# A change to a kernel

A Trainium2 kernel in raw Bass. Each change is traced through the code before it is run; then its result is given, and at the end why.

## The inputs

The reference program's inputs, by name, type and shape:

~~~text
x: float32 [2, 1024, 256]
ctx_1024: float32 [2, 77, 256]
mask_BxS2_bk0: bool [2, 77]
g_xattn: float32 [1]
g_ffn: float32 [1]
L0_xattn_W: float32 [256, 256]
L0_xattn_b: float32 [256]
L0_ffn_w_router: float32 [256, 8]
L0_ffn_fc1_w: float32 [8, 256, 512]
L0_ffn_fc2_w: float32 [8, 256, 256]
L0_ffn_gate_w: float32 [256, 512]
L0_ffn_up_w: float32 [256, 512]
L0_ffn_down_w: float32 [512, 256]
~~~

## The kernel

This version passes the check below. Parts that the changes do not touch are left out, as marked.

~~~python
import concourse.bass as bass
from concourse import mybir
from contextlib import ExitStack
F32 = mybir.dt.float32
F32R = mybir.dt.float32r
BF16 = mybir.dt.bfloat16
U16 = mybir.dt.uint16
I32 = mybir.dt.int32
U8 = mybir.dt.uint8
ALU = mybir.AluOpType
ACT = mybir.ActivationFunctionType
X = mybir.AxisListType.X
P = 128
B, S, D = 2, 1024, 256
J = 77
E, I = 8, 256
F = 512
TOK = B * S
NT = TOK // P
TB = S // P
NG = 8
# ... lines 22 to 29 left out
REGION = TOK + P
PAD_ROW = E * REGION
ROW = D + 8
F0, F1, F2, F3 = (D // 2 + i for i in range(4))
N_TILES = (2 * TOK + E * (P - 1)) // P
NOWHERE = 1.0e6
BIG = 1.0e30
EPS = 1e-5
SCH = 6
WCH = 3 * E
CHUNKS = SCH + WCH
SLOTS = 4
LOADS = 8
# ... lines 43 to 53 stand in the diff
    halves = rows.rearrange("s (h c) -> (s h) c", h=2)
    parts = nc.dram_tensor("parts", [2 * TOK, D], F32).ap()
    x_v = x.rearrange("b (p t) d -> b p t d", t=TB)
    out_v = out.rearrange("b (p t) d -> b p t d", t=TB)
    parts_v = parts.rearrange("(k g p t) d -> k g p t d", k=2, g=NS, t=ST)
    with ExitStack() as ctx:
        here = [16640]
        def at_byte(name, shape, dt, byte):
            return nc.alloc_sbuf_tensor_at(name, shape, dt, offset=byte)
        def sb(name, shape, dt=F32):
            n = 1
            for d in shape[1:]:
                n *= d
            n *= 2 if dt in (BF16, U16) else 1 if dt is U8 else 4
            h = at_byte(name, shape, dt, here[0])
            here[0] += (n + 31) // 32 * 32
            return h
        def sem(name):
            return ctx.enter_context(nc.semaphore(name))
# ... lines 73 to 86 left out
        xt = at_byte("xt", [P, LOADS, K, P], F32, hrows_at)
        xinfo = at_byte("xinfo", [P, LOADS, 4], F32, hrows_at + LOADS * 1024)
# ... lines 89 to 97 left out
        sw_raw = at_byte("sw_raw", [P, SCH, 512], F32, sw_at + SCH * 2048)
        ew_raw = at_byte("ew_raw", [P, WCH, 512], F32, ew_lo_at)
        a1 = ew_hi_at + 12 * 2048
        xn = [at_byte(f"xn{i}", [P, GT, D], F32, a1 + 2048 * i) for i in range(2)]
        xt_hi = [at_byte(f"xt_hi{i}", [P, K, GN], F32R, a1 + 4096 + 2048 * i) for i in range(2)]
        xt_lo = [at_byte(f"xt_lo{i}", [P, K, GN], F32R, act_lo_at + 2048 * i) for i in range(2)]
        xp = [at_byte(f"xp{i}", [P, K, GN], F32, a1 + 8192 + 2048 * i) for i in range(2)]
        wt = at_byte("wt", [P, K, D], F32, a1 + 12288)
        wt_hi = at_byte("wt_hi", [P, K, D], F32R, act_hi_at)
        wt_lo = at_byte("wt_lo", [P, K, D], F32R, act_hi_at + 2048)
        y_raw = at_byte("y_raw", [J, B, D], F32, a1 + 14336)
        y_lo = at_byte("y_lo", [J, B, D], F32R, a1 + 14336)
        y_hi = at_byte("y_hi", [J, B, D], F32R, ew_hi_at + 6 * 2048)
        yT = at_byte("yT", [P, K, B * J], F32, a1 + 16384)
        yp = at_byte("yp", [P, K, B * J], F32, a1 + 17664)
        a2 = a1 + 18944
        s_in = [at_byte(f"s_in{i}", [P, GT, J], F32, a2 + 640 * i) for i in range(2)]
        eT_hi = [at_byte(f"eT_hi{i}", [J, GN], F32R, a2 + 1280 + 1024 * i) for i in range(2)]
        eT_lo = [at_byte(f"eT_lo{i}", [J, GN], F32R, ew_hi_at + 7 * 2048 + 1024 * i) for i in range(2)]
        mbias = at_byte("mbias", [P, B, J], F32, a2 + 3328)
        mrow = at_byte("mrow", [P, B, J], U8, a2 + 3968)
        a3 = ew_hi_at + 8 * 2048
        lgx = at_byte("lgx", [P, HT, 2 * E], F32, a3)
        lg = at_byte("lg", [P, HT, E], F32, a3 + 512)
        qa = at_byte("qa", [P, HT, E], F32, a3 + 768)
# ... lines 123 to 130 stand in the diff
        low_buf = at_byte("low_buf", [P, NT, D], F32, ew_hi_at)
        high_buf = at_byte("high_buf", [P, NT, D], F32, ew_hi_at + 16384)
        ident = sb("ident", [P, P])
        ones = sb("ones", [P, P], BF16)
        before = sb("before", [P, P], BF16)
        sm = sb("sm", [P, SMALL])
        bcol = sm[:, 2:2 + K]
# ... lines 138 to 155 left out
        s_inv = sb("s_inv", [P, NT])
        pick = sb("pick", [P, NT, E], BF16)
        mx = sb("mx", [P, 2, NT])
        idx = sb("idx", [P, 2, NT])
        wsm = sb("wsm", [P, 4, NT])
        slotf = sb("slotf", [P, 2, HT])
        slot = sb("slot", [P, NH, 2, HT], I32)
# ... lines 163 to 173 stand in the diff
        t_exp = sb("t_exp", [P, N_TILES])
        t_expm = sb("t_expm", [P, N_TILES])
        t_w = sb("t_w", [P, N_TILES], I32)
        t_off = sb("t_off", [P, N_TILES], I32)
        t_offf = sb("t_offf", [P, N_TILES])
        dst_tmp = sb("dst_tmp", [P, N_TILES])
        dst = sb("dst", [P, N_TILES], I32)
        w_t = sb("w_t", [P, N_TILES])
        pad_rows = sb("pad_rows", [P, ROW])
        assert here[0] <= 229376, here[0]
        bank = [ctx.enter_context(nc.psum_tensor(f"bank{i}", [P, 512], F32)) for i in range(8)]
        GU = ((bank[0], bank[1]), (bank[2], bank[3]))
        BD = ((bank[4], bank[7]), (bank[5], bank[6]), (bank[4], bank[7]), (bank[5], bank[6]))
        BP = (bank[1], bank[7])
# ... lines 188 to 195 stand in the diff
        x_in = [sem(f"x_in{g}") for g in range(NG)]
        small_in, wt_in, yT_in, y_in, mask_in = (sem(n) for n in ("small_in", "wt_in", "yT_in", "y_in", "mask_in"))
        chunk_in = [sem(f"chunk_in{i}") for i in range(CHUNKS // 2)]
        tile_in = [sem(f"tile_in{i}") for i in range(LOADS)]
        info_in = [sem(f"info_in{i}") for i in range(LOADS)]
        part_out = [sem(f"part_out{i}") for i in range(SLOTS)]
        low_in = [sem(f"low_in{g}") for g in range(NS)]
        high_in = [sem(f"high_in{g}") for g in range(NS)]
        def after(eng, name, value):
            if not (isinstance(value, int) and value <= 0):
                eng.wait_ge(s[name], value)
        def bc_mid(ap, n):
            return ap.unsqueeze(1).broadcast_to([ap.shape[0], n, ap.shape[1]])
        def bc_last(ap, n):
            return ap.unsqueeze(2).broadcast_to([ap.shape[0], ap.shape[1], n])
        def at(t3, i):
            return t3[:, bass.ds(i, 1), :].rearrange("p a d -> p (a d)")
        def batch_of(g):
            return g // (NG // B)
        def chunk_bufs(i):
            c = ORDER[i]
# ... lines 217 to 231 stand in the diff
            def load_x(g):
                b, t = g // (NG // B), GT * (g % (NG // B))
                sp.dma_start(acc[:, GT * g:GT * g + GT, :], x_v[b, :, t:t + GT, :]).then_inc(x_in[g], 16)
            sp.dma_start(acc[0:P // 2, 0:GT, :], x_v[0, 0:P // 2, 0:GT, :]).then_inc(x_in[0], 16)
            load_x(1)
            sp.dma_start(sm[:], small).then_inc(small_in, 16)
            sp.dma_start(mrow[:], mask).then_inc(mask_in, 16)
# ... lines 239 to 241 left out
            for i in range(0, CHUNKS, 2):
                c = ORDER[i]
                to = sw_raw[:, c:c + 2, :] if c < SCH else ew_raw[:, c - SCH:c - SCH + 2, :]
                sp.dma_start(to, chunks[c:c + 2].rearrange("c p n -> p c n")).then_inc(chunk_in[i // 2], 16)
            after(sp, "const_r", 7)
            sp.dma_start(rows[PAD_ROW:PAD_ROW + P, :], pad_rows[:].bitcast(U16)).then_inc(s["pads"], 16)
            after(sp, "tb", 2)
            for e in range(E):
                c = sp.value_load(cnti[0:1, 0, e:e + 1], min_val=0, max_val=TOK)
                sp.dma_start(rows[bass.ds(c + e * REGION, P), :], pad_rows[:].bitcast(U16)).then_inc(s["pads"], 16)
            after(sp, "pads", 16 * (E + 1))
            after(sp, "tiles_known", 3)
            off = []
            for t in range(0, N_TILES, 8):
                off += nc.values_load_multi_w_load_instructions(
                    t_off[0:1, t:min(t + 8, N_TILES)], engines=(mybir.EngineType.SP,), min_val=0, max_val=2 * PAD_ROW,
                    skip_runtime_bounds_check_because="t_off is a row of the table or PAD_ROW, by construction")[1]
            after(sp, "scattered", 16 * 2 * NT)
            for t in range(N_TILES):
# ... lines 261 to 267 left out
            for part, landed, buf in ((0, low_in, low_buf), (1, high_in, high_buf)):
                least = (TOK if part == 0 else 2 * TOK) // P // SLOTS
                n = [sp.value_load(turns_n[0:1, part, p:p + 1], min_val=16 * least, max_val=16 * N_TILES)
# ... lines 271 to 282 left out
            after(sp, "dn_added", TOK // P)
            sp.dma_start(out_v[B - 1, :, TB - 2:TB, :], acc[:, NT - 2:NT, :]).then_inc(s["outs"], 16)
            for p in range(SLOTS):
                sp.wait_ge(part_out[p], 16 * ((N_TILES + SLOTS - 1 - p) // SLOTS))
            after(sp, "outs", 16 * (NS + 1))
        @block.gpsimd
        def _(pool):
# ... lines 290 to 296 left out
            def rstd(which, sl, ve, mv, nm, rs):
                n = sl.stop - sl.start
                pool.tensor_scalar(ve[:, sl], mv[:, sl, 1], EPS, None, ALU.add).then_inc(s["pre" + which], 1)
                pool.tensor_scalar(nm[:, sl], mv[:, sl, 0], -1.0, None, ALU.mult).then_inc(s["pre" + which], 1)
# ... lines 301 to 303 left out
            def rstd_first(g0, g1):
                pool.wait_ge(s["mean1"], g1)
                rstd("1", slice(GT * g0, GT * g1), ve1, mv1, nm1, rs1).then_inc(s["rstd1"], g1 - g0)
            def norm_first(g):
                after(pool, "rstd1", g + 1)
                after(pool, "xt_ps", g - 1)
                for j in range(GT):
                    i = GT * g + j
                    pool.tensor_scalar(xn[g % 2][:, j, :], acc[:, i, :], nm1[:, i:i + 1], rs1[:, i:i + 1],
                                       ALU.add, ALU.mult).then_inc(s["xn_ready"], 1)
            def rstd_second(g):
                pool.wait_ge(s["mean2"], g + 1)
                sl = slice(GT * g, GT * g + GT)
                rstd("2", sl, ve2, mv2, nm2, rs2).then_inc(s["pow2"], 1)
                pool.wait_ge(s["pow2"], g + 1)
                pool.tensor_tensor(out=nb2[:, sl], in0=nm2[:, sl], in1=rs2[:, sl], op=ALU.mult).then_inc(s["rstd2"], 1)
# ... lines 320 to 324 left out
                .then_inc(s["rstd1"], 1)
            rstd_first(1, 2)
            pool.memset(ones[:], 1.0).then_inc(s["const_c"], 1)
            norm_first(1)
            rstd_first(2, 3)
            def constants():
                pool.wait_ge(s["const_c"], 1)
# ... lines 332 to 338 stand in the diff
                pool.iota(hrows[:, 0:NT, F0].rearrange("p (g t) -> p g t", g=NS), pattern=[[SN, NS], [1, ST]], base=0,
                          channel_multiplier=ST, allow_small_or_imprecise_dtypes=True).then_inc(s["const_r"], 1)
                pool.memset(hrows[:, 0:NT, ROW - 4:ROW], 0.0).then_inc(s["const_r"], 1)
                pool.memset(pad_rows[:, 0:F0], 0.0).then_inc(s["const_r"], 1)
                pool.memset(pad_rows[:, F0:F1], NOWHERE).then_inc(s["const_r"], 1)
                pool.memset(pad_rows[:, F1:ROW], 0.0).then_inc(s["const_r"], 3)
            def weight_fields(h):
                sl = slice(HT * h, HT * h + HT)
                after(pool, "tg_half", 2)
                after(pool, "w_tanh", h + 1)
                pool.tensor_scalar(hrows[:, sl, F2], wsm[:, 3, sl], tgh[:, 0:1], tgh[:, 0:1], ALU.mult, ALU.add)\
                    .then_inc(s["fields"], 1)
                pool.tensor_scalar(hrows[:, sl, F3], wsm[:, 3, sl], tgh[:, 1:2], None, ALU.mult)\
                    .then_inc(s["fields"], 1)
            def scatter(h, n0, n1):
                if n0 == 0:
                    after(pool, "fields", 2 * (h + 1))
                    after(pool, "low_expert", h + 1)
                    after(pool, "const_r", 7)
                    after(pool, "slots", h + 1)
                for n in range(n0, n1):
                    k, i = n % 2, n // 2
                    after(pool, "h_planes", 2 * ((HT * h + i) // GT + 1))
                    pool.indirect_dma_start(
# ... lines 363 to 368 stand in the diff
                    norm_first(t + 2)
                if 0 <= t - 2:
                    rstd_second(t - 2)
                if t + 3 < NG:
                    rstd_first(t + 3, t + 4)
                if t == 0:
                    constants()
                for i in range(done, done + chunks_at(t - 1)):
                    cut_lo(pool, i)
# ... lines 378 to 399 stand in the diff
                after(pool, "y_sb", t + 1)
                pool.indirect_dma_start(
                    out=parts, out_offset=bass.IndirectOffsetOnAxis(ap=dst[:, t:t + 1], axis=0),
                    in_=y_out[:, t % SLOTS, :], in_offset=None, bounds_check=2 * TOK - 1, oob_is_err=False,
                ).then_inc(part_out[t % SLOTS], 16)
        @block.scalar
        def _(a):
            a.dma_start(acc[P // 2:P, 0:GT, :], x_v[0, P // 2:P, 0:GT, :]).then_inc(x_in[0], 16)
            a.dma_start(wt[:], W_t).then_inc(wt_in, 16)
            a.dma_start(yT[:], ctx_t).then_inc(yT_in, 16)
            a.dma_start(y_raw[:], ctx_in).then_inc(y_in, 16)
            def hi(out_, in_, name):
# ... lines 412 to 418 stand in the diff
                hi(chunk_bufs(i)[1], chunk_bufs(i)[0], "chunk_h")
            a.wait_ge(small_in, 16)
            a.activation(tg[:], sm[:, 0:2], ACT.Tanh).then_inc(s["tanh_g"], 1)
            hi(wr[:, :, 0:E], wr_raw, "wr_h")
            a.wait_ge(wt_in, 16)
            hi(wt_hi[:], wt[:], "wt_h")
# ... lines 425 to 428 left out
            def context_relu():
                after(a, "yp_ps", 1)
                for o in range(K):
                    a.activation(yp[:, o, :], bank[5][:, o * B * J:(o + 1) * B * J], ACT.Relu, bias=bcol[:, o:o + 1])\
                        .then_inc(s["yp_r"], 1)
            def copy_xt(g):
                after(a, "xt_ps", g + 1)
                after(a, "xp_ps", K * (g - 1))
                hi(xt_hi[g % 2][:].rearrange("p k n -> p (k n)"), bank[0][:], "xt_h")
# ... lines 438 to 449 left out
            def copy_eT(g):
                after(a, "eT_ps", g + 1)
                after(a, "mt_ps", g - 1)
                hi(eT_hi[g % 2][:], bank[3][0:J, 0:GN], "eT_h")
# ... lines 454 to 459 left out
            def planes(g):
                after(a, "h_ready", GT * (g + 1))
                after(a, "hT_ps", g)
# ... lines 463 to 468 left out
            def turn_h(g):
                after(a, "hT_ps", g + 1)
                hi(ht_hi[:, :, g * GN:(g + 1) * GN], bank[5][:].rearrange("p (k n) -> p k n", k=K), "ht_h")
            def silu(n):
                after(a, "gate_ps", n + 1)
                after(a, "act_l", n - 1)
                a.activation(act[:, n % 2, :], GU[n % 2][0][:], ACT.Silu).then_inc(s["sil"], 1)
            def silu_hi(n):
                after(a, "prod", n + 1)
                after(a, "dn_ps", n - 1)
                hi(act_hi[:, n % 2, :], act[:, n % 2, :], "act_h")
            def weight_tanh(h):
                sl = slice(HT * h, HT * h + HT)
                after(a, "wts", 3 * (h + 1))
                a.activation(wsm[:, 3, sl], wsm[:, 2, sl], ACT.Tanh).then_inc(s["w_tanh"], 1)
# ... lines 484 to 487 left out
            for t in range(NG):
# ... lines 489 to 503 left out
                for i in range(done, done + chunks_at(t)):
                    cut_hi(i)
# ... lines 506 to 518 left out
            silu(1)
            silu_hi(0)
            turn_h(NG - 2)
            silu_hi(1)
            norm_second(NG - 1)
            silu(2)
            turn_h(NG - 1)
# ... lines 526 to 540 stand in the diff
                    planes(7)
            def m_x(t, p):
                a.wait_ge(tile_in[t % LOADS], 16 * (t // LOADS + 1))
                after(a, "h1_ps", t - 1)
                hi(m_xt_hi[:, p, :], xt[:, t % LOADS].rearrange("p k n -> p (k n)"), "xT_h")
            def m_silu(t, p):
                after(a, "h1_ps", t + 1)
# ... lines 548 to 564 left out
            after(a, "act_l", U0)
# ... lines 566 to 568 left out
            after(a, "dn_ps", U0)
            m_a(0, 0)
            m_x(3, 1)
            for t in range(2, N_TILES):
                m_silu(t, t % 2)
                m_a(t - 1, 1 - t % 2)
                if t + 2 < N_TILES:
                    m_x(t + 2, t % 2)
                m_y(t - 2, t % 2)
            m_a(N_TILES - 1, (N_TILES - 1) % 2)
            for t in (N_TILES - 2, N_TILES - 1):
                m_y(t, t % 2)
            after(a, "aT_ps", N_TILES)
# ... lines 582 to 586 left out
            after(a, "dn_added", TOK // P - 2)
            a.dma_start(out_v[B - 1, :, TB - ST:TB - 2, :], acc[:, NT - ST:NT - 2, :]).then_inc(s["outs"], 16)
        @block.vector
        def _(v):
            TT, TS, STT = v.tensor_tensor, v.tensor_scalar, v.scalar_tensor_tensor
            def lo(out_, in_, hi_, name):
                return TT(out_, in_, hi_.bitcast(F32), ALU.subtract).then_inc(s[name], 1)
# ... lines 594 to 601 left out
            def softmax_in(g):
                after(v, "sc_ps", g + 1)
                after(v, "eT_ps", g - 1)
                TT(s_in[g % 2][:], bank[2][:, 0:GT * J].rearrange("p (t j) -> p t j", t=GT),
                   bc_mid(mbias[:, batch_of(g), :], GT), ALU.add).then_inc(s["sc_in"], 1)
                after(v, "sc_in", g + 1)
                v.tensor_reduce(s_max[:, GT * g:GT * g + GT], s_in[g % 2][:], X, ALU.max, negate=True)\
                    .then_inc(s["sc_max"], 1)
            def softmax_out(g):
                sl = slice(GT * g, GT * g + GT)
                after(v, "sc_exp", GT * (g + 1))
                v.reciprocal(s_inv[:, sl], s_sum[:, sl]).then_inc(s["s_inv"], 1)
            def residual(g):
                after(v, "mt_ps", g + 1)
                after(v, "s_inv", g + 1)
                for j in range(GT):
                    i = GT * g + j
                    STT(out=acc[:, i, :], in0=bank[4][:, j * D:j * D + D], scalar=s_inv[:, i:i + 1], in1=acc[:, i, :],
                        op0=ALU.mult, op1=ALU.add).then_inc(s["resid"], 1)
# ... lines 621 to 628 left out
            def turn_x(g):
                after(v, "xt_h", g + 1)
                lo(xt_lo[g % 2][:].rearrange("p k n -> p (k n)"), bank[0][:],
                   xt_hi[g % 2][:].rearrange("p k n -> p (k n)"), "xt_l")
            def turn_e(g):
                after(v, "eT_h", g + 1)
                lo(eT_lo[g % 2][:], bank[3][0:J, 0:GN], eT_hi[g % 2][:], "eT_l")
            def turn_h(g):
                after(v, "ht_h", g + 1)
                sl = slice(g * GN, (g + 1) * GN)
                lo(ht_lo[:, :, sl], bank[5][:].rearrange("p (k n) -> p k n", k=K), ht_hi[:, :, sl], "ht_l")
            def product(n):
                after(v, "sil", n + 1)
                after(v, "up_ps", n + 1)
                if n // FC < NS - 1:
                    TT(act[:, n % 2, :], act[:, n % 2, :], GU[n % 2][1][:], ALU.mult).then_inc(s["prod"], 1)
                else:
                    STT(out=act[:, n % 2, :], in0=act[:, n % 2, :], scalar=tg[:, 1:2], in1=GU[n % 2][1][:],
                        op0=ALU.mult, op1=ALU.mult).then_inc(s["prod"], 1)
            def product_lo(n):
                after(v, "act_h", n + 1)
                after(v, "dn_ps", n - 1)
                lo(act_lo[:, n % 2, :], act[:, n % 2, :], act_hi[:, n % 2, :], "act_l")
            def add_down(g):
                after(v, "dn_ps", FC * g + FC if g < NS - 1 else 0)
                for j in range(ST):
                    i = ST * g + j
                    down_ = BD[g][j // 2][:, (j % 2) * D:(j % 2) * D + D]
                    if g < NS - 1:
                        STT(out=acc[:, i, :], in0=down_, scalar=tg[:, 1:2], in1=acc[:, i, :],
                            op0=ALU.mult, op1=ALU.add).then_inc(s["dn_added"], 1)
                    else:
                        after(v, "last_ps", j // 2 + 1)
                        TT(acc[:, i, :], acc[:, i, :], down_, ALU.add).then_inc(s["dn_added"], 1)
            v.wait_ge(x_in[0], 32)
            for j in range(GT):
# ... lines 665 to 668 left out
                TS(ve1[:, j:j + 1], mv1[:, j, 1:2], EPS, None, ALU.add).then_inc(s["var_first"], 1)
            after(v, "rstd_first", 1)
            for j in range(GT):
                if j == GT - 1:
                    after(v, "rstd1", 1)
                TS(xn[0][:, j, :], acc[:, j, :], mv1[:, j, 0:1], rs1[:, j:j + 1], ALU.subtract, ALU.mult)\
# ... lines 675 to 681 left out
            TS(mbias[:], mrow[:], -BIG, None, ALU.mult).then_inc(s["mask_b"], 1)
# ... lines 683 to 685 left out
            TS(tgh[:, 0:1], tg[:, 1:2], 0.5, None, ALU.mult).then_inc(s["tg_half"], 1)
            TS(tgh[:, 1:2], tg[:, 1:2], -1.0 / TOK, None, ALU.mult).then_inc(s["tg_half"], 1)
            stats_first(3)
            n = {"rt": 0, "tb": 0}
            def then(ins, name="rt"):
                ins.then_inc(s[name], 1)
                n[name] += 1
                v.wait_ge(s[name], n[name])
            def read_logits(h):
                after(v, "lg_ps", (NG // NH) * (h + 1))
                lp = bank[6][:, HT * h * 2 * E:HT * (h + 1) * 2 * E].rearrange("p (t e) -> p t e", e=2 * E)
                v.tensor_copy(lgx[:], lp).then_inc(s["lg_read"], 1)
            def top(h, k):
                sl = slice(HT * h, HT * h + HT)
                then(v.tensor_reduce(mx[:, k, sl], lg[:], X, ALU.max))
                then(TT(qa[:], lg[:], bc_last(mx[:, k, sl], E), ALU.is_equal))
                then(TT(qa[:], qa[:], bc_mid(e_m8[:], HT), ALU.mult))
                then(v.tensor_reduce(idx[:, k, sl], qa[:], X, ALU.min))
                then(TT(oh[:, k], bc_mid(e_m8[:], HT), bc_last(idx[:, k, sl], E), ALU.is_equal))
            def first_choice(h):
                after(v, "lg_read", h + 1)
                then(TT(lg[:], lgx[:, :, 0:E], lgx[:, :, E:2 * E], ALU.add))
                top(h, 0)
            def second_choice(h):
                sl = slice(HT * h, HT * h + HT)
                then(STT(out=lg[:], in0=oh[:, 0], scalar=-BIG, in1=lg[:], op0=ALU.mult, op1=ALU.add))
                top(h, 1)
                TT(pick[:, sl, :], oh[:, 0], oh[:, 1], ALU.add).then_inc(s["picked"], 1)
            def weigh(h):
                sl = slice(HT * h, HT * h + HT)
                after(v, "picked", h + 1)
                TT(wsm[:, 0, sl], idx[:, 0, sl], idx[:, 1, sl], ALU.is_lt).then_inc(s["wts"], 1)
                TT(wsm[:, 1, sl], mx[:, 0, sl], mx[:, 1, sl], ALU.subtract).then_inc(s["wts"], 1)
                TT(hrows[:, sl, F1], idx[:, 0, sl], idx[:, 1, sl], ALU.min).then_inc(s["low_expert"], 1)
                after(v, "wts", 3 * h + 2)
                STT(out=wsm[:, 2, sl], in0=wsm[:, 0, sl], scalar=-0.5, in1=wsm[:, 1, sl], op0=ALU.add, op1=ALU.mult)\
                    .then_inc(s["wts"], 1)
            def slots(h, ps):
                after(v, "rank_ps", h + 1)
                rk = ps[:, 0:HT * E].rearrange("p (t e) -> p t e", e=E)
                TT(place[:], rk, bc_mid(e_reg[:], HT), ALU.add).then_inc(s["placed"], 1)
                after(v, "placed", h + 1)
                then(TT(q[:].rearrange("p k t e -> p k (t e)"), oh[:].rearrange("p k t e -> p k (t e)"),
                        bc_mid(place[:].rearrange("p t e -> p (t e)"), 2), ALU.mult))
# ... lines 730 to 740 stand in the diff
                softmax_in(t - 1)
                if 4 <= t:
                    turn_h(t - 4)
                if 2 <= t:
                    residual(t - 2)
                if 0 <= t - 2:
                    stats_second(t - 2)
                if t == 1:
                    after(v, "y_h", 1)
                    STT(out=y_lo[:], in0=y_raw[:], scalar=tg[0:J, 0:1], in1=y_hi[:].bitcast(F32), op0=ALU.mult,
# ... lines 751 to 757 stand in the diff
                    stats_first(5)
                if t <= 2:
                    turn_x(t + 1)
                if t == NG - 1:
                    first_choice(0)
                turn_e(t - 1)
                if 3 <= t < NG - 1:
# ... lines 765 to 772 left out
            residual(NG - 2)
            turn_h(NG - 4)
            turn_e(NG - 1)
            slots(0, bank[7])
            turn_h(NG - 3)
            stats_second(NG - 2)
            softmax_out(NG - 1)
# ... lines 780 to 803 stand in the diff
            cut_later(5)
# ... lines 805 to 844 stand in the diff
                    add_down(u // FC - 1)
                cut_later(u, slice(0, 1))
                product_lo(u)
                cut_later(u, slice(1, None))
            def m_x(t, p):
                after(v, "xT_h", t + 1)
                lo(m_xt_lo[:, p, :], xt[:, t % LOADS].rearrange("p k n -> p (k n)"), m_xt_hi[:, p, :], "xT_l")
            def m_dst(t):
                i = t % LOADS
                v.wait_ge(info_in[i], 16 * (t // LOADS + 1))
                after(v, "t_expm", 1)
                TS(dst_tmp[:, t:t + 1], xinfo[:, i, 1:2], t_expm[:, t:t + 1], float(TOK),
                   ALU.not_equal, ALU.mult).then_inc(s["dst_t"], 1)
                after(v, "dst_t", t + 1)
                TT(dst[:, t:t + 1], dst_tmp[:, t:t + 1], xinfo[:, i, 0:1], ALU.add).then_inc(s["dst_f"], 1)
                STT(out=w_t[:, t:t + 1], in0=dst_tmp[:, t:t + 1], scalar=xinfo[:, i, 3:4],
                    in1=xinfo[:, i, 2:3], op0=ALU.mult, op1=ALU.add).then_inc(s["w_f"], 1)
            def m_prod(t, p):
                after(v, "m_sil", t + 1)
                TT(act[:, p, 0:I], act[:, p, 0:I], M_H[p][:, I:2 * I], ALU.mult).then_inc(s["m_prod"], 1)
# ... lines 865 to 880 left out
            for t in range(2, N_TILES):
                m_prod(t, t % 2)
                m_a(t - 1, 1 - t % 2)
                if t + 2 < N_TILES:
                    m_x(t + 2, t % 2)
                    m_dst(t + 2)
            m_a(N_TILES - 1, (N_TILES - 1) % 2)
            def add_low(g):
                sl = slice(ST * g, ST * g + ST)
                v.wait_ge(low_in[g], 16)
                after(v, "dn_added", ST * min(g + 1, NS - 1))
                TT(acc[:, sl, :], acc[:, sl, :], low_buf[:, sl, :], ALU.add).then_inc(s["low_added"], 1)
            def add_high(g):
                sl = slice(ST * g, ST * g + ST)
                v.wait_ge(high_in[g], 16)
                after(v, "low_added", g + 1)
                TT(acc[:, sl, :], acc[:, sl, :], high_buf[:, sl, :], ALU.add).then_inc(s["done"], 1)
# ... lines 898 to 912 left out
        def _(pe):
            both = lambda h, l, *ix: (h[ix], l[ix])
            full_ = slice(None)
# ... lines 916 to 924 left out
            def project_context():
                pe.wait_ge(wt_in, 16)
                pe.wait_ge(yT_in, 16)
                for o in range(K):
                    for k in range(K):
                        ins = pe.matmul(bank[5][:, o * B * J:(o + 1) * B * J], wt[:, k, o * P:o * P + P], yT[:, k, :],
                                        start=k == 0, stop=k == K - 1)
                ins.then_inc(s["yp_ps"], 1)
            def turn_x(g):
                after(pe, "xn_ready", GT * g)
                after(pe, "xt_l", g)
                for j in range(GT):
                    if g == 0:
                        after(pe, "xn_first", j + 1)
                    for k in range(K):
                        ins = pe.transpose(bank[0][:, k * GN + j * P:k * GN + j * P + P],
                                           xn[g % 2][:, j, k * P:(k + 1) * P], ident[:])
                ins.then_inc(s["xt_ps"], 1)
            def project(g):
# ... lines 944 to 946 left out
                for i, (w_, x_) in enumerate(((wt_hi, xt_hi), (wt_lo, xt_hi), (wt_hi, xt_lo))):
# ... lines 948 to 955 left out
            def scores(g):
# ... lines 957 to 960 left out
                for j in range(GT):
                    for k in range(K):
                        ins = pe.matmul(bank[2][:, j * J:(j + 1) * J], xp[g % 2][:, k, j * P:j * P + P],
                                        yp[:, k, b * J:(b + 1) * J], start=k == 0, stop=k == K - 1)
                ins.then_inc(s["sc_ps"], 1)
            def turn_e(g):
                after(pe, "sc_exp", GT * (g + 1))
                after(pe, "eT_l", g)
                for j in range(GT):
                    ins = pe.transpose(bank[3][0:J, j * P:(j + 1) * P], s_in[g % 2][:, j, :], ident[:])
                ins.then_inc(s["eT_ps"], 1)
            def matched(g):
# ... lines 973 to 976 left out
                for j in range(GT):
                    ins = mm3(bank[4][:, j * D:j * D + D],
                              lambda k: both(eT_hi[g % 2], eT_lo[g % 2], full_, slice(j * P, j * P + P)),
                              lambda k: both(y_hi, y_lo, full_, b, full_), 1)
                ins.then_inc(s["mt_ps"], 1)
            def turn_h(g):
                after(pe, "h_ready", GT * (g + 1))
                after(pe, "yp_r", K)
                after(pe, "ht_l", g)
                for k in range(K):
                    for j in range(GT):
                        ins = pe.transpose(bank[5][:, k * GN + j * P:k * GN + j * P + P],
                                           hsplit[:, GT * g + GT + j, k, 0:P], ident[:])
                ins.then_inc(s["hT_ps"], 1)
            def router(g):
                after(pe, "ht_l", g + 1)
                for j in range(GT):
                    i = GT * g + j
                    at_ = i * 2 * E
                    for k in range(K):
                        pe.matmul(bank[6][:, at_:at_ + 2 * E], ht_hi[:, k, i * P:(i + 1) * P], wr[:, k, :],
                                  start=k == 0, stop=False, skip_group_check=True)
                        ins = pe.matmul(bank[6][:, at_:at_ + E], ht_lo[:, k, i * P:(i + 1) * P], wr[:, k, 0:E],
                                        start=False, stop=k == K - 1, skip_group_check=True)
                ins.then_inc(s["lg_ps"], 1)
            def rank_in_tile(h, ps):
                here_ = HT * h
                pe.matmul(ps[:, 0:HT * E], before[:], pick[:, here_:here_ + HT, :].rearrange("p t e -> p (t e)"),
                          start=True, stop=False, skip_group_check=True)
            def rank_past(h, ps, j):
                t0, t1 = max(0, j + 1 - HT * h), HT + 1 if h == NH - 1 else HT
                return pe.matmul(ps[:, t0 * E:t1 * E].rearrange("p (t e) -> p t e", e=E), ones[:],
                                 bc_mid(pick[:, j, :], t1 - t0), start=False, stop=t1 == t0 + 1, skip_group_check=True)
            def rank_first(ps):
                after(pe, "picked", 1)
                rank_in_tile(0, ps)
                for j in range(HT - 1):
                    ins = rank_past(0, ps, j)
                ins.then_inc(s["rank_ps"], 1)
            def shared_in(ps, n, c, name):
                g, f = n // FC, n % FC
                mm3(ps[:], lambda k: both(sw_hi, sw_lo, full_, c + k, slice(f * P, f * P + P)),
                    lambda k: both(ht_hi, ht_lo, full_, k, slice(g * SN, (g + 1) * SN)), K).then_inc(s[name], 1)
            def gate(n):
                after(pe, "ht_l", (SN // GN) * (n // FC + 1))
                after(pe, "chunk_lp", 4)
                after(pe, "prod", n - 1)
                shared_in(GU[n % 2][0], n, 0, "gate_ps")
            def up(n):
                shared_in(GU[n % 2][1], n, 2, "up_ps")
# ... lines 1027 to 1029 left out
            def gate_up_down(n, m):
                g, f = n // FC, n % FC
                e, b = m // FC, m % FC
                after(pe, "ht_l", (SN // GN) * (g + 1))
                after(pe, "prod", n - 1)
                fs, gs = slice(f * P, f * P + P), slice(g * SN, (g + 1) * SN)
                gate_to, up_to = GU[n % 2]
                rest = [(k, x_, y_) for k in range(K) for x_, y_ in ((sw_hi, ht_hi), (sw_hi, ht_lo), (sw_lo, ht_hi))]
                if n == 5:
                    after(pe, "picked", NH)
                for i, (k, x_, y_) in enumerate(rest):
                    ins = pe.matmul(gate_to[:], x_[:, k, fs], y_[:, k, gs], start=i == 0, stop=i == len(rest) - 1,
                                    skip_group_check=True)
                    if i == len(rest) - 1:
                        ins.then_inc(s["gate_ps"], 1)
                    if n == 5:
                        if i == 0:
                            rank_in_tile(1, bank[5])
                        for j in range(3 * i, min(3 * i + 3, NT)):
                            ins = rank_past(1, bank[5], j)
                if n == 5:
                    ins.then_inc(s["rank_ps"], 1)
                after(pe, "act_l", m + 1)
                down_may_write(e, b)
                for i, (k, x_, y_) in enumerate(rest):
                    ins = pe.matmul(up_to[:], x_[:, 2 + k, fs], y_[:, k, gs], start=i == 0, stop=i == len(rest) - 1,
                                    skip_group_check=True)
                    if i == len(rest) - 1:
                        ins.then_inc(s["up_ps"], 1)
                    for j2 in (2 * i, 2 * i + 1):
                        j, way = j2 // 3, j2 % 3
                        a_, w_ = ((act_hi, sw_hi), (act_hi, sw_lo), (act_lo, sw_hi))[way]
                        ins = pe.matmul(BD[e][j // 2][:, (j % 2) * D:(j % 2) * D + D], a_[:, m % 2, j * P:j * P + P],
                                        w_[:, 4 + b // 2, (b % 2) * D:(b % 2) * D + D],
                                        start=b == 0 and j % 2 == 0 and way == 0, stop=b == FC - 1 and way == 2,
                                        skip_group_check=True)
# ... lines 1066 to 1072 stand in the diff
                g, f = n // FC, n % FC
                after(pe, "chunk_lp", SCH)
                after(pe, "act_l", n + 1)
                down_may_write(g, f)
                for j in range(ST):
                    ins = mm3(BD[g][j // 2][:, (j % 2) * D:(j % 2) * D + D],
                              lambda k: both(act_hi, act_lo, full_, n % 2, slice(j * P, j * P + P)),
                              lambda k: both(sw_hi, sw_lo, full_, 4 + f // 2, slice((f % 2) * D, (f % 2) * D + D)),
                              1, first=f == 0 and j % 2 == 0, last=g < NS - 1 and f == FC - 1, lone=False)
                if n < UNITS - 1:
                    ins.then_inc(s["dn_ps"], 1)
# ... lines 1084 to 1091 left out
            for _ in range(12):
                pe.matmul(bank[2][:, 0:P], ident[:], ident[:], start=True, stop=True)
# ... lines 1094 to 1121 left out
            after(pe, "lg_read", 1)
            after(pe, "const_c", 2)
            rank_first(bank[7])
# ... lines 1125 to 1135 left out
            after(pe, "placed", 1)
# ... lines 1137 to 1147 left out
            def weights(e, c, lo_, hi_):
                return tuple(at(w, 3 * e + c)[:, lo_:hi_] for w in (ew_hi, ew_lo))
            def m_up(t, p, e):
                after(pe, "xT_l", t + 1)
                after(pe, "m_prod", t - 1)
                mm3(M_H[p][:], lambda k: both(m_xt_hi, m_xt_lo, full_, p, slice(k * P, k * P + P)),
# ... lines 1154 to 1156 left out
                after(pe, "aT_l", t)
                for k in range(K):
                    ins = pe.transpose(M_A[:, k * P:(k + 1) * P], act[:, p, k * P:(k + 1) * P], ident[:])
                ins.then_inc(s["aT_ps"], 1)
            def m_down(t, p, e):
                after(pe, "aT_l", t + 1)
                after(pe, "y_sb", t - 1)
# ... lines 1164 to 1175 stand in the diff
            m_up(0, 0, e[0])
            down(U0 - 1)
            after(pe, "prod", U0)
            e.append(expert_of(1))
            m_up(1, 1, e[1])
            m_turn_a(0, 0)
            e.append(expert_of(2))
            m_up(2, 0, e[2])
            after(pe, "dn_added", ST * 3)
            for t in range(2, N_TILES):
# ... lines 1186 to 1188 left out
                if t + 1 < N_TILES:
                    e.append(expert_of(t + 1))
                    m_up(t + 1, 1 - p, e[t + 1])
            m_turn_a(N_TILES - 1, (N_TILES - 1) % 2)
            for t in (N_TILES - 2, N_TILES - 1):
                m_down(t, t % 2, e[t])
            after(pe, "aT_l", N_TILES)
            gate_up(U0)
            after(pe, "m_prod", N_TILES)
# ... lines 1198 to 1233 left out
~~~

## The check

Each version is built for the chip and then run in the instruction-level simulator with its race detector on. The run must end, and the outputs must be finite and agree with the reference within bounds. A version can fail by a data race, a semaphore race, a deadlock, NaN or inf, wrong values, a read of memory that it has not written, or a refusal by the build. The simulator fills memory that was never written with NaN and refuses most reads of bytes that still belong to an earlier tile. The race detector takes semaphore waits and drains, with what follows from them, as order. Queue order serves between TensorE's matmuls and transposes, except in the row-tile case below; on another engine it does not order a compute instruction's write after an earlier compute instruction's read, whatever the distance. It also counts as data races, when nothing orders them, two engines on one PSUM bank and 32-partition quadrant, reads included; two matmuls from different row tiles of one tiling mode into one bank and quadrant; and two Pool instructions in which different Q7 cores both read or both write the same 16 partitions, the cores being counted from each operand's start partition. A wait on an engine's compute instruction covers its earlier compute instructions. Most reads of SBUF or PSUM bytes last written under another tensor's name are refused, padding included.

## Change 1, to the kernel above

~~~diff
--- before.py
+++ after.py
@@ -43,11 +43,14 @@
 SMALL = 2 + K + K * E
 NH = 2
 HT = NT // NH
-IN_A = 7
+IN_A = 6
 HELD = 2
 U0 = UNITS - HELD
-MID = tuple(IN_A + 2 * i for i in range(5))
-LATER = {3: 1, 4: 1, 5: 1, 6: 1, 7: 2, 8: 2, 9: 2, 10: 3, 11: 3, 12: 2}
+EARLY = (6, 7, 8, 9)
+MID = (13, 16, 19, 22, 25)
+POOL_HI = EARLY + MID
+ACT_HI = tuple(i for i in range(CHUNKS) if i not in POOL_HI)
+LATER = {0: 1, 1: 2, 2: 1, 3: 2, 4: 2, 5: 1, 6: 1, 7: 1, 8: 3, 9: 2, 10: 3, 11: 3, 12: 2}
 ORDER = list(range(SCH + 8)) + list(range(SCH + 12, CHUNKS)) + list(range(SCH + 8, SCH + 12))
 def build(nc, x, ctx_t, ctx_in, mask, small, W_t, chunks, out):
     rows = nc.dram_tensor("rows", [PAD_ROW + P, 2 * ROW], U16).ap()
@@ -123,8 +126,9 @@
         oh = at_byte("oh", [P, 2, HT, E], F32, a3 + 1024)
         place = at_byte("place", [P, HT, E], F32, a3 + 1536)
         q = at_byte("q", [P, 2, HT, E], F32, a3 + 1792)
-        cmp9 = at_byte("cmp9", [P, N_TILES, E + 1], F32, a3 + 4096)
-        cmp9b = at_byte("cmp9b", [P, N_TILES, E + 1], F32, a3 + 4096 + 1408)
+        cmp8 = at_byte("cmp8", [P, N_TILES, E], F32, a3 + 4096)
+        tri = at_byte("tri", [P, E, E], F32, a3 + 4096 + 1408)
+        tri_n = at_byte("tri_n", [P, E, E], F32, a3 + 4096 + 1664)
         m_xt_hi = at_byte("m_xt_hi", [P, 2, D], F32R, ht_hi_at)
         m_xt_lo = at_byte("m_xt_lo", [P, 2, D], F32R, ht_hi_at + 2048)
         y_out = at_byte("y_out", [P, SLOTS, D], F32, ht_hi_at + 8192)
@@ -163,11 +167,12 @@
         e_m8 = sb("e_m8", [P, E])
         e_reg = sb("e_reg", [P, E])
         tix = sb("tix", [P, N_TILES])
-        e9 = sb("e9", [P, E + 1])
         down3 = sb("down3", [P, SLOTS])
         cnt = sb("cnt", [P, E])
         cnti = sb("cnti", [P, 3, E], I32)
-        cum = sb("cum", [P, 5, E])
+        cum = sb("cum", [P, E])
+        n_tiles = sb("n_tiles", [P, E])
+        step = sb("step", [P, E])
         turns_f = sb("turns_f", [P, 2, SLOTS])
         turns_i = sb("turns_i", [P, 2, SLOTS], I32)
         turns_n = sb("turns_n", [P, 2, SLOTS], I32)
@@ -188,8 +193,8 @@
         M_H, M_Y, M_A = (bank[2], bank[3]), (bank[4], bank[7]), bank[1]
         names = """const_i const_c const_r const_m stats1 mean1 mean_first var_first rstd_first pre1 rstd1 xn_first xn_ready yp_ps yp_r tanh_g tg_half mask_b wr_h wr_l
             xt_ps xt_h xt_l wt_h wt_l y_h y_l xp_ps xp sc_ps sc_in sc_max sc_exp eT_ps eT_h eT_l mt_ps s_inv resid stats2 mean2 pre2 pow2 rstd2 h_ready h_planes
-            hT_ps ht_h ht_l lg_ps lg_read rt picked rank_ps placed wts low_expert w_sign w_tanh fields slots t_expm scattered pads tb tiles_known
-            chunk_h chunk_lp chunk_lv gate_ps up_ps sil prod act_h act_l dn_ps dn_added
+            hT_ps ht_h ht_l lg_ps lg_read rt picked rank_ps placed wts low_expert w_sign w_tanh fields slots t_expm scattered pads cnt_read tb tiles_known
+            chunk_h chunk_hp chunk_lp chunk_lv gate_ps up_ps sil prod act_h act_l dn_ps dn_added
             xT_h xT_l h1_ps m_sil m_prod aT_ps aT_h aT_l y2_ps y_sb dst_t dst_f w_f
             low_added done last_ps outs""".split()
         s = {n: sem(n) for n in names}
@@ -217,15 +222,16 @@
             raw_, hi_, lo_ = (sw_raw, sw_hi, sw_lo) if c < SCH else (ew_raw, ew_hi, ew_lo)
             c = c if c < SCH else c - SCH
             return raw_[:, c, :], hi_[:, c, :], lo_[:, c, :]
-        def by_pool(i):
-            return i < IN_A or i in MID
         def chunks_at(slot_):
             return 1 if 1 <= slot_ <= IN_A else 0
         def cut_lo(eng, i):
-            after(eng, "chunk_h", i + 1)
+            if i in POOL_HI:
+                after(eng, "chunk_hp", POOL_HI.index(i) + 1)
+            else:
+                after(eng, "chunk_h", ACT_HI.index(i) + 1)
             raw_, hi_, lo_ = chunk_bufs(i)
             eng.tensor_tensor(out=lo_, in0=raw_, in1=hi_.bitcast(F32), op=ALU.subtract)\
-                .then_inc(s["chunk_lp" if by_pool(i) else "chunk_lv"], 1)
+                .then_inc(s["chunk_lp" if i < IN_A else "chunk_lv"], 1)
         block = ctx.enter_context(nc.Block())
         @block.sync
         def _(sp):
@@ -332,7 +338,7 @@
                 pool.affine_select(out=before[:], in_=ones[:], compare_op=ALU.is_gt, fill=0.0, base=0,
                                    pattern=[[1, P]], channel_multiplier=-1).then_inc(s["const_c"], 1)
                 for t_, step_, n_, base_, by_row in ((e_m8, 1, E, -E, 0), (e_reg, REGION, E, 0, 0),
-                                                     (tix, 1, N_TILES, 0, 0), (e9, 1, E + 1, 0, 0),
+                                                     (tix, 1, N_TILES, 0, 0),
                                                      (down3, -1, SLOTS, SLOTS - 1, 0)):
                     pool.iota(t_[:], pattern=[[step_, n_]], base=base_, channel_multiplier=by_row,
                               allow_small_or_imprecise_dtypes=True).then_inc(s["const_c"], 1)
@@ -363,6 +369,12 @@
                         out=rows, out_offset=bass.IndirectOffsetOnAxis(ap=slot[:, h, k, i:i + 1], axis=0),
                         in_=hwords[:, HT * h + i, :], in_offset=None, bounds_check=PAD_ROW - 1, oob_is_err=False,
                     ).then_inc(s["scattered"], 16)
+            def pool_hi(i):
+                pool.wait_ge(chunk_in[i // 2], 16)
+                if i == MID[0]:
+                    after(pool, "mt_ps", NG)
+                raw_, hi_, _ = chunk_bufs(i)
+                pool.tensor_copy(hi_, raw_).then_inc(s["chunk_hp"], 1)
             done = 0
             for t in range(NG):
                 if t + 2 < NG:
@@ -378,22 +390,24 @@
                 done += chunks_at(t - 1)
             for i in range(done, IN_A):
                 cut_lo(pool, i)
+            for i in EARLY:
+                pool_hi(i)
             weight_fields(0)
             scatter(0, 0, 1)
             rstd_second(NG - 2)
             scatter(0, 1, 3)
             rstd_second(NG - 1)
             scatter(0, 3, 8)
-            cut_lo(pool, MID[0])
+            pool_hi(MID[0])
             scatter(0, 8, 12)
-            cut_lo(pool, MID[1])
+            pool_hi(MID[1])
             scatter(0, 12, 2 * HT)
-            cut_lo(pool, MID[2])
+            pool_hi(MID[2])
             weight_fields(1)
             scatter(1, 0, 6)
-            cut_lo(pool, MID[3])
+            pool_hi(MID[3])
             scatter(1, 6, 11)
-            cut_lo(pool, MID[4])
+            pool_hi(MID[4])
             scatter(1, 11, 2 * HT)
             for t in range(N_TILES):
                 after(pool, "dst_f", t + 1)
@@ -412,7 +426,7 @@
                 return a.activation(out_, in_, ACT.Identity).then_inc(s[name], 1)
             def cut_hi(i):
                 a.wait_ge(chunk_in[i // 2], 16)
-                if i == IN_A:
+                if i == ACT_HI[IN_A]:
                     after(a, "mt_ps", NG)
                 if i == CHUNKS - 4:
                     after(a, "tiles_known", 3)
@@ -526,15 +540,15 @@
             silu_hi(2)
             planes(4)
             planes(5)
-            i = IN_A
+            later = ACT_HI[IN_A:]
+            for i in later[0:2]:
+                cut_hi(i)
             for n in range(3, U0 - 1):
                 if n == 5:
                     weight_tanh(1)
                 silu(n)
-                more = 3 if n < 6 else 2
-                for j in range(i, i + more):
-                    cut_hi(j)
-                i += more
+                for i in later[2 * n - 4:2 * n - 2]:
+                    cut_hi(i)
                 silu_hi(n)
                 if n == 3:
                     planes(6)
@@ -730,11 +744,11 @@
                 then(v.tensor_reduce(slotf[:], q[:], X, ALU.add))
                 v.tensor_copy(slot[:, h], slotf[:]).then_inc(s["slots"], 1)
             def cut_later(u, some=slice(None)):
-                mine = [i for i in range(IN_A, CHUNKS) if i not in MID]
+                mine = range(IN_A, CHUNKS)
                 first = sum(m for w, m in LATER.items() if w < u)
                 for i in mine[first:first + LATER.get(u, 0)][some]:
                     cut_lo(v, i)
-                    after(v, "chunk_lv", mine.index(i) + 1)
+                    after(v, "chunk_lv", i - IN_A + 1)
             turn_x(1)
             after(v, "mask_b", 1)
             for t in range(1, NG):
@@ -751,7 +765,7 @@
                         op1=ALU.subtract).then_inc(s["y_l"], 1)
                     stats_first(4)
                 if t == NG - 1:
-                    after(v, "const_c", 7)
+                    after(v, "const_c", 6)
                     read_logits(0)
                 softmax_out(t - 1)
                 if t == 2:
@@ -780,24 +794,29 @@
             product(0)
             residual(NG - 1)
             stats_second(NG - 1)
+            cut_later(0)
             product_lo(0)
             product(1)
             turn_h(NG - 2)
             product_lo(1)
+            cut_later(1)
             product(2)
             turn_h(NG - 1)
             product_lo(2)
+            cut_later(2)
             read_logits(1)
             first_choice(1)
+            cut_later(3, slice(0, 1))
             product(3)
             second_choice(1)
             product_lo(3)
-            cut_later(3)
+            cut_later(3, slice(1, None))
             weigh(1)
             product(4)
             cut_later(4)
+            TT(tri[:], bc_mid(e_m8[:], E), bc_last(e_m8[:], E), ALU.is_le).then_inc(s["tb"], 1)
             slots(1, bank[5])
-            v.tensor_copy(cnt[:], bank[5][:, HT * E:(HT + 1) * E]).then_inc(s["tb"], 1)
+            v.tensor_copy(cnt[:], bank[5][:, HT * E:(HT + 1) * E]).then_inc(s["cnt_read"], 1)
             product_lo(4)
             product(5)
             add_down(0)
@@ -805,40 +824,35 @@
             product_lo(5)
             n["tb"] = 1
             v.wait_ge(s["tb"], 1)
+            after(v, "cnt_read", 1)
             then(v.tensor_copy(cnti[:, 0, :], cnt[:]), "tb")
             then(TS(cnti[:, 1, :], cnt[:], float(P - 1), None, ALU.add), "tb")
             then(TS(cnti[:, 2, :], cnti[:, 1, :], 7, None, ALU.arith_shift_right), "tb")
-            then(v.tensor_copy(cum[:, 0, :], cnti[:, 2, :]), "tb")
+            then(v.tensor_copy(n_tiles[:], cnti[:, 2, :]), "tb")
             product(6)
-            for i, d in enumerate((1, 2, 4)):
-                v.tensor_copy(cum[:, i + 1, 0:d], cum[:, i, 0:d]).then_inc(s["tb"], 1)
-                n["tb"] += 1
-                then(TT(cum[:, i + 1, d:E], cum[:, i, d:E], cum[:, i, 0:E - d], ALU.add), "tb")
+            TS(step[:], n_tiles[:], -float(P), float(REGION), ALU.mult, ALU.add).then_inc(s["tb"], 1)
+            n["tb"] += 1
+            then(TT(tri_n[:], tri[:], bc_mid(n_tiles[:], E), ALU.mult), "tb")
+            then(v.tensor_reduce(cum[:], tri_n[:], X, ALU.add), "tb")
             for k in range(2):
-                TS(turns_f[:, k, :], down3[:], cum[:, 3, E - 2 + k:E - 1 + k], None, ALU.add).then_inc(s["tb"], 1)
+                TS(turns_f[:, k, :], down3[:], cum[:, E - 2 + k:E - 1 + k], None, ALU.add).then_inc(s["tb"], 1)
             n["tb"] += 2
             product_lo(6)
             cut_later(6)
             v.wait_ge(s["tb"], n["tb"])
             then(v.tensor_copy(turns_i[:], turns_f[:]), "tb")
             TS(turns_n[:], turns_i[:], 2, 4, ALU.arith_shift_right, ALU.logical_shift_left).then_inc(s["tiles_known"], 1)
-            then(TT(cmp9[:, :, 0:E], bc_mid(cum[:, 3, :], N_TILES), bc_last(tix[:], E), ALU.is_le), "tb")
-            then(v.tensor_reduce(t_exp[:], cmp9[:, :, 0:E], X, ALU.add), "tb")
+            then(TT(cmp8[:], bc_mid(cum[:], N_TILES), bc_last(tix[:], E), ALU.is_le), "tb")
+            then(v.tensor_reduce(t_exp[:], cmp8[:], X, ALU.add), "tb")
             TS(t_w[:], t_exp[:], float(E - 1), None, ALU.min).then_inc(s["tiles_known"], 1)
             TS(t_expm[:], t_exp[:], -float(E), None, ALU.add).then_inc(s["t_expm"], 1)
-            then(TT(cum[:, 4, :], cum[:, 3, :], cum[:, 0, :], ALU.subtract), "tb")
             product(7)
-            then(STT(out=cum[:, 2, :], in0=cum[:, 4, :], scalar=-float(P), in1=e_reg[:], op0=ALU.mult, op1=ALU.add), "tb")
-            v.memset(cmp9b[:, :, E], float(PAD_ROW)).then_inc(s["tb"], 1)
-            n["tb"] += 1
-            then(STT(out=cmp9b[:, :, 0:E], in0=bc_last(tix[:], E), scalar=float(P), in1=bc_mid(cum[:, 2, :], N_TILES),
-                     op0=ALU.mult, op1=ALU.add), "tb")
+            then(TT(cmp8[:], cmp8[:], bc_mid(step[:], N_TILES), ALU.mult), "tb")
             product_lo(7)
             cut_later(7)
-            then(TT(cmp9[:], bc_mid(e9[:], N_TILES), bc_last(t_exp[:], E + 1), ALU.is_equal), "tb")
-            then(TT(cmp9b[:], cmp9b[:], cmp9[:], ALU.mult), "tb")
-            then(v.tensor_reduce(t_offf[:], cmp9b[:], X, ALU.add), "tb")
-            TS(t_off[:], t_offf[:], 2.0, None, ALU.mult).then_inc(s["tiles_known"], 1)
+            then(v.tensor_reduce(t_offf[:], cmp8[:], X, ALU.add), "tb")
+            then(STT(out=t_offf[:], in0=tix[:], scalar=float(P), in1=t_offf[:], op0=ALU.mult, op1=ALU.add), "tb")
+            TS(t_off[:], t_offf[:], float(PAD_ROW), 2.0, ALU.min, ALU.mult).then_inc(s["tiles_known"], 1)
             for u in range(8, U0 - 1):
                 product(u)
                 if u % FC == 1:
@@ -1066,7 +1080,7 @@
                 ins.then_inc(s["dn_ps"], 1)
             def down_may_write(g, f):
                 if f == 0 and g == 1:
-                    after(pe, "tb", 1)
+                    after(pe, "cnt_read", 1)
                 elif f == 0:
                     after(pe, "dn_added", ST * (g - 1))
             def down(n):
@@ -1164,12 +1178,12 @@
                 mm3(M_Y[p][:, 0:D], lambda k: both(act_hi, act_lo, full_, p, slice(k * P, k * P + P)),
                     lambda k: weights(e, 2, k * D, k * D + D), K).then_inc(s["y2_ps"], 1)
             after(pe, "slots", NH)
-            after(pe, "tb", 1)
+            after(pe, "cnt_read", 1)
             gate_up(U0 - 1)
             down(U0 - 3)
             down(U0 - 2)
-            after(pe, "chunk_lp", IN_A + len(MID))
-            after(pe, "chunk_lv", CHUNKS - IN_A - len(MID))
+            after(pe, "chunk_lp", IN_A)
+            after(pe, "chunk_lv", CHUNKS - IN_A)
             after(pe, "sil", U0)
             after(pe, "tiles_known", 3)
             e = [expert_of(0)]
~~~

### Trace

1. The hunks, in order.
 - Constants: `IN_A` 7 to 6; `EARLY`, `MID` = (13,16,19,22,25), `POOL_HI`, `ACT_HI`; `LATER` re-dealt.
 - SBUF aliases: `cmp9`/`cmp9b` become `cmp8`, `tri`, `tri_n`.
 - Small tiles: `e9` removed; `cum` cut to [P, E]; `n_tiles`, `step` added.
 - Semaphores: `cnt_read` and `chunk_hp` added.
 - `cut_lo` picks `chunk_hp` or `chunk_h`; `chunk_lp` is for i < 6.
 - Pool: the `e9` iota goes, `pool_hi` copies are added, MID low cuts go.
 - ScalarE: the `mt_ps` wait moves to `ACT_HI[IN_A]`; the later high cuts are spread as 2 before the loop, then 2 per trip.
 - VectorE: `cut_later` covers all of 6..29; `const_c` wait 7 to 6; new calls at 0, 1, 2; table arithmetic rewritten.
 - TensorE: `tb` 1 becomes `cnt_read` 1; final `chunk_lp`/`chunk_lv` counts change.

2. Chunk lists. CHUNKS = 6 + 24 = 30. `ACT_HI` = 0..5, 10, 11, 12, 14, 15, 17, 18, 20, 21, 23, 24, 26, 27, 28, 29, which is 21 entries; with 9 in `POOL_HI` that is 30. The `LATER` values sum to 1+2+1+2+2+1+1+1+3+2+3+3+2 = 24 = CHUNKS - 6, matching the wait on `chunk_lv`. `chunk_lp` gets 6 increments for i < 6. Both totals agree.

3. Aliases of the high halves moved to Pool. `ORDER[6..9]` = 6..9, so EARLY writes `ew_hi` 0 to 3. Of the printed aliases, `y_hi` is at 6, `eT_lo` at 7, `a3` at 8 and `a1` at 12; `low_buf` is used only later. What the left-out allocation lines put at 1 to 3 is not printed, so nothing rests on it. i = 13 is `ew_hi` 7, over `eT_lo`; `after(pool, "mt_ps", NG)` precedes that copy, and TensorE's last matched matmul is the last reader of `eT_lo`. On ScalarE, `ACT_HI[6]` = 10 takes the same wait before chunk 12, which overwrites `y_hi`. These close.

4. `pool_hi` operand legality: SBUF fp32 in, SBUF F32R out, no PSUM, so GpSimd may do it. Its low cut is on VectorE behind `chunk_hp`, with the index from `POOL_HI` in Pool's own order 6,7,8,9,13,16,... That closes on `after(eng, "chunk_hp", POOL_HI.index(i) + 1)`.

5. Constants. `const_c`: `ones` 1, `before` 2, `e_m8` 3, `e_reg` 4, `tix` 5, `down3` 6. The wait for 6 covers all that `tri`, `step` and `cmp8` read.

6. Table layout. N_TILES = 5112 // 128 = 39. `cmp8` takes 39*8*4 = 1248 bytes from a3+4096; `tri` is 256 bytes at +1408, `tri_n` 256 at +1664, ending at +1920. All lie within `ew_hi` 10, a chunk written only by i = 28. They are disjoint from `oh`, `place`, `q`, which end at a3+2304.

7. Table values. `tri[e, e']` is 1 when e' <= e, so `cum[e]` is the inclusive sum. REGION = 2176 and `step` = 2176 - 128*n. For a tile of expert e the sum over finished experts gives 2176e - 128*cum[e-1]; adding 128t gives the row. With all eight finished the sum is PAD_ROW + 128(t - total), and `ALU.min` with PAD_ROW holds it there. Values are right.

8. `tb` and `cnt_read`. `tri` gives `tb` 1, `cnti[:, 0]` gives 2, so SP's `after(sp, "tb", 2)` still means counts are present. The `cnt` copy out of bank 5 signals `cnt_read`, which VectorE waits on before reading `cnt` and TensorE waits on before its down write in `down_may_write`. No race appears.

9. ScalarE loop. `later = ACT_HI[6:]`, indexed: 0:10, 1:11, 2:12, 3:14, 4:15, 5:17, 6:18, 7:20, 8:21, 9:23, 10:24, 11:26, 12:27, 13:28, 14:29. Indices 0 and 1 go before the loop.
 - n = 3: `later[2:4]` = 12, 14.
 - n = 4: 15, 17.
 - n = 5: 18, 20.
 - n = 6: 21, 23.
 - n = 7: `later[10:12]` = 24, 26.
 - n = 8: 27, 28; n = 9: 29.
 All 15 are cut once.

10. Does the pull-forward meet a wait? `cut_hi` has `if i == CHUNKS - 4: after(a, "tiles_known", 3)`, and CHUNKS - 4 = 26. In the old schedule, from i = 7 with three per trip for n = 3, 4, 5 and two afterwards, chunk 26 fell in trip n = 11. Now it falls in trip n = 7. The trip reads `silu(n)`, then the `cut_hi` calls, then `silu_hi(n)`. So ScalarE stands at `tiles_known` >= 3 before issuing `silu_hi(7)`.

11. Who gives the third `tiles_known`? VectorE's printed increments are `turns_n` (1), `t_w` (2) and `t_off` (3). The order before the third is `product(7)`, the `cmp8` multiply, `product_lo(7)`, `cut_later(7)`, the `t_offf` reduce, the fused add, then `TS(t_off[:], ...)`. `product_lo(7)` begins with `after(v, "act_h", 8)`.

12. Who gives `act_h` 8? `silu_hi` alone is printed with that name before this point: units 0, 1, 2 before the loop, then 3 to 6, making seven. The eighth is `silu_hi(7)`, which sits after `cut_hi(26)` in ScalarE's program. A wait on an engine's stream holds everything after it, and the Trainium skill's description of ScalarE and VectorE queues is strict FIFO, so neither instruction can be pulled ahead.

13. Could the cycle be avoided by another engine? ScalarE waits for `tiles_known` 3; VectorE waits for `act_h` 8, held behind ScalarE. Pool and TensorE increment neither in the printed code. The third `tiles_known` is VectorE's own `t_off`, whose instruction is after the wait. SP's `after(sp, "tiles_known", 3)` expects the same count. The cycle closes on every schedule.

14. Does something earlier stop the run? Up to there, `cut_later(6)` takes i = 15 (offset 9), needing `chunk_h` 11, and ScalarE issues it in trip 4. `cut_later(4)` takes offsets 6 and 7, i = 12 (trip 3) and i = 13 (Pool, after four scatters' worth of its queue). Pool's scatter 0 needs `slots` 1 and `low_expert` 1, both from the first half of VectorE's work, plus `tg_half`, `w_tanh` 1 and `h_planes`; none depends on chunk 13. The earlier trips move.

15. Weighing. The new aliases, values and counters hold in the printed lines; unseen allocations at `ew_hi` 1 to 3 remain the only possible earlier race. The certain fault is the two-engine cycle: ScalarE at `tiles_known` >= 3 in trip 7 before `silu_hi(7)`, and VectorE at `act_h` >= 8 in `product_lo(7)` before the third `tiles_known`. The forecast is that the run never ends.

Verdict before the run: it deadlocks (chance of passing: 2 in 100).

### Result

The version deadlocked.

~~~text
DeadlockException: Deadlock detected!
simulate(): machine quiescent with 41 timeline(s) still parked — deadlock:
  core 0 I-1349: parked on SemWait { wait: SyncWait { sync_type: semaphore, id: 190, ant_name: Some("dst_f"), wait_mode: sem_ge_imm, wait_value: Some(1), wait_reg: None }, receive_overhead_ns: 8 }
  core 0 I-1826: parked on SemWait { wait: SyncWait { sync_type: semaphore, id: 166, ant_name: Some("tiles_known"), wait_mode: sem_ge_imm, wait_value: Some(3), wait_reg: None }, receive_overhead_ns: 8 }
  core 0 I-2842: parked on SemWait { wait: SyncWait { sync_type: semaphore, id: 175, ant_name: Some("act_h"), wait_mode: sem_ge_imm, wait_value: Some(8), wait_reg: None }, receive_overhead_ns: 11 }
  core 0 I-319: parked on SemWait { wait: SyncWait { sync_type: semaphore, id: 166, ant_name: Some("tiles_known"), wait_mode: sem_ge_imm, wait_value: Some(3), wait_reg: None }, receive_overhead_ns: 0 }
  core 0 I-4192: parked on SemWait { wait: SyncWait { sync_type: semaphore, id: 176, ant_name: Some("act_l"), wait_mode: sem_ge_imm, wait_value: Some(8), wait_reg: None }, receive_overhead_ns: 29 }
[cut]
~~~

## Trying a fix

Steps 10 to 13 found this. The parked `tiles_known` 3, `act_h` 8 and, downstream, `act_l` 8 fit that cycle; the message is cut. Chunk 26 overwrites `a3`, and its wait is kept. Shifting the split by one chunk puts it in trip 8, after `silu_hi(7)`.

~~~diff
--- before.py
+++ after.py
@@ -542,5 +542,5 @@
             planes(5)
             later = ACT_HI[IN_A:]
-            for i in later[0:2]:
+            for i in later[0:1]:
                 cut_hi(i)
             for n in range(3, U0 - 1):
@@ -548,5 +548,5 @@
                     weight_tanh(1)
                 silu(n)
-                for i in later[2 * n - 4:2 * n - 2]:
+                for i in later[2 * n - 5:2 * n - 3]:
                     cut_hi(i)
                 silu_hi(n)
~~~

Trip 7 now cuts 23 and 24, so `silu_hi(7)` gives `act_h` 8 and VectorE can reach `t_off`; trip 8 cuts 26 and 27, trip 9 cuts 28 and 29. All 15 are still cut once, in the order of `ACT_HI`, and each no later than the unit whose `cut_later` needs it. The remaining risk is a race that the deadlock hid, likely at the early Pool copies over `ew_hi` 1 to 3. Chance of passing: 80 in 100.

The patched version passed the check.

The run bears out the cycle and the cure: chunk 26 now stands in trip 8, behind `silu_hi(7)`, with its wait kept and no wait added. Given up is one of the two high cuts before the loop; chunk 11 moves into trip 3, and chunks 14, 17, 20, 23, 26 and 28 each move one trip later. The forecast's race over `ew_hi` 1 to 3, a guess at left-out lines, did not show. The patched version was not run on a chip.

## Why change 1 failed

The deciding rule is in the code: a wait holds the later instructions of its own stream. The old schedule had the same wait but reached chunk 26 only in trip 11, after `silu_hi(7)`. The wait itself guards `oh` and `cmp8`, aliases of `ew_hi` that the late chunks overwrite.

A chip would hang too (not run): the cycle is in the instruction streams, and the Trainium skill's page on debugging hangs names an unsatisfiable set of waits as a cause.

The trace in hindsight. The forecast was right. Steps 9 to 13 decided it, and they hold.

Step 14 is false in "after four scatters' worth of its queue": `pool_hi(MID[0])` follows three `scatter` calls, (0, 0, 1), (0, 1, 3) and (0, 3, 8), eight DMAs in all. The deadlock does not turn on it.

Step 3 left open what lies at `ew_hi` 1 to 3. The failing run did not report it, and the patched version keeps the same `EARLY` copies and passed, so the check raised nothing there.

To carry over. When work is moved earlier in one engine's stream, list the waits inside the moved calls and check that each awaited increment does not depend, directly or through other engines, on an instruction that now stands later in that same engine's stream.
